# A change to a kernel

A Trainium2 kernel in raw Bass. Each change is traced through the code before it is run; then its result is given, and at the end why.

## The inputs

The reference program's inputs, by name, type and shape:

~~~text
x: float32 [1024, 512]
src: int32 [32768]
dst: int32 [32768]
L0_gnn_weight: float32 [512, 512]
L0_gnn_bias: float32 [512]
L0_ffn_Wg: float32 [512, 8]
L0_ffn_bg: float32 [8]
L0_ffn_W1: float32 [8, 512, 256]
L0_ffn_b1: float32 [8, 256]
L0_ffn_W2: float32 [8, 256, 512]
L0_ffn_b2: float32 [8, 512]
L0_ffn_Ws1: float32 [512, 256]
L0_ffn_bs1: float32 [256]
L0_ffn_Ws2: float32 [256, 512]
L0_ffn_bs2: float32 [512]
L1_gnn_weight: float32 [8, 512, 512]
L1_gnn_bias: float32 [512]
L1_ffn_weight: float32 [512, 512]
~~~

## The kernel

This version passes the check below. Parts that the changes do not touch are left out, as marked.

~~~python
from contextlib import ExitStack
import concourse.bass as bass
from concourse import mybir
F32 = mybir.dt.float32
F32R = mybir.dt.float32r
BF16 = mybir.dt.bfloat16
I32 = mybir.dt.int32
U32 = mybir.dt.uint32
ALU = mybir.AluOpType
ACT = mybir.ActivationFunctionType
AX_X = mybir.AxisListType.X
ABSMAX = bass.bass_isa.ReduceOp.absmax
MAX = bass.bass_isa.ReduceOp.max
P = 128
N = 1024
D = 512
NB = N // P
KD = D // P
# ... lines 19 to 22 left out
NW = N // WD
SH = P // WD
SL = N // SH
# ... lines 26 to 28 left out
DPT = N // TILES
# ... lines 30 to 40 left out
HALVES = N // 512
# ... lines 42 to 45 left out
TOP = 2
CHUNKS = TOP * NB
BLKS = (TOP * N + NR * (P - 1)) // P
PARKED = 2
BR = 64
XS, YS = 3, 2
# ... lines 52 to 60 left out
    return e if e < PARKED else e + 3
def turn_bank(i, m):
    return (4 if i == 0 else 6) + m % 2
def build(nc, x_in, src_in, dst_in, w0_in, bias0_in, wg_in, bg_in, w1_in, b1_in, bs1_in, w2_in, b2_in,
          wc_in, bias1_in, wf_in, out):
    ctx = ExitStack()
    with ctx:
        base = (nc.sbuf_base + 31) // 32 * 32
        def at(name, shape, dt, offset):
            return nc.alloc_sbuf_tensor_at(name, shape, dt, offset=base + int(offset * KB))
        def sem(name):
            return ctx.enter_context(nc.semaphore(name))
        AT = at("AT", [P, NB, N], F32R, 0)
        xT_hi = at("xT_hi", [P, KD, N], F32R, 32)
        xT_lo = at("xT_lo", [P, KD, N], F32R, 48)
        x = at("x", [P, NB, D], F32, 64)
        U = 80
        xh = at("xh", [P, 2, D], F32, 200)
        ident = at("ident", [P, P], F32, 204)
        identb = at("identb", [P, P], BF16, 204.5)
        stats = at("stats", [P, NB, 6], F32, 204.75)
        meanvar = at("meanvar", [P, 4, NB, 2], F32, 205)
        veps = at("veps", [P, 4, NB], F32, 205.25)
        rstd = at("rstd", [P, 4, NB], F32, 205.375)
        shift = veps
        nhalf = at("nhalf", [P, NB], F32, 205.5)
        chosen = at("chosen", [P, CHUNKS + 1, NR], BF16, 205.5625)
        degs = at("degs", [P, 8, NB], F32, 205.875)
        bs1T = at("bs1T", [P, FB], F32, 206.125)
        few = at("few", [P, 32], F32, 206.25)
        (mult_max, mult_max_all, w_amax, w_amax_all, w_scale, w_unscale, x_amax, x_amax_all) = \
            (few[:, c:c + 1] for c in range(8))
        block_maxs = few[:, 8:8 + NB]
        x_scale, x_unscale, out_scale = (few[:, c:c + 1] for c in (16, 17, 18))
        last_ends = few[:, 19:21]
        last_norm = few[:, 21:23]
        most_before = few[:, 23:24]
        smallest = few[:, 24:25]
        bigflag = at("bigflag", [1, 1], I32, 206.375)
        wg_hilo = at("wg_hilo", [P, KD, 16], F32R, 206.5)
        wg_raw = at("wg_raw", [P, KD, 8], F32, 206.75)
        bgb = at("bgb", [P, 8], F32, 206.875)
        onecol = at("onecol", [P, 2], F32R, 206.9375)
        earlier = at("earlier", [P, P], BF16, 207)
        starts = at("starts", [P, 4, 2 * NR], F32, 207.25)
        onesb = at("onesb", [P, 2], BF16, 206.15625)
# ... lines 107 to 114 stand in the diff
        B = at("B", [P, NB, N], BF16, U + 32)
        y = at("y", [P, NB, D], F32, U + 48)
        y_hi = at("y_hi", [P, NB, D], F32R, U + 0)
        y_lo = at("y_lo", [P, NB, D], F32R, U + 16)
        w0_raw = at("w0_raw", [P, KD, D], F32, U + 96)
        w0_hi = at("w0_hi", [P, KD, D], F32R, U + 104)
        w0_lo = at("w0_lo", [P, KD, D], F32R, U + 112)
        src_i = at("src_i", [P, 2 * P], I32, U + 0)
        dst_i = at("dst_i", [P, 2 * P], I32, U + 1)
        shi_i = at("shi_i", [P, 2 * P], I32, U + 2)
        slo_i = at("slo_i", [P, 2 * P], I32, U + 3)
        joint = at("joint", [P, 2 * P], F32, U + 4)
        slo = at("slo", [P, 2 * P], F32, U + 5)
        rel = at("rel", [P, TILES], BF16, 28)
        sT = at("sT", [P, TILES], BF16, 28.5)
        jconst = at("jconst", [P, RC, 2], BF16, 29)
        tbase = at("tbase", [P, TILES], F32, 30)
        zerob = at("zerob", [P, P], BF16, 31)
        wbase = at("wbase", [P, NW], F32, 31.25)
        tilemm_i = at("tilemm_i", [P, 2, 2], I32, 31.5)
        tilemm = at("tilemm", [P, 2, 2], F32, 31.5625)
        tileno = at("tileno", [P, 2, 2], F32, 31.625)
        off = at("off", [P, 4], F32, 31.6875)
        offall = at("offall", [1, 1], F32, 31.75)
        unsorted = at("unsorted", [1, 1], I32, 31.8125)
        bias0 = at("bias0", [P, D], F32, U + 94)
        at_stage = at("at_stage", [P, AT_RING, 512], F32, U + 96)
        oh_rows = [at(f"oh_rows{i}", [P, TG // 2, RC, 2], BF16, U + 64 + 6 * i) for i in range(3)]
        oh_cols = [at(f"oh_cols{i}", [P, TG // 2, SL, 2], BF16, U + 82 + 4 * i) for i in range(3)]
        sF = at("sF", [P, TILES], F32, U + 76)
        jT = at("jT", [P, TILES], F32, U + 77)
        oh_row = at("oh_row", [P, RING, 2, P], BF16, U + 64)
        oh_col = at("oh_col", [P, RING, 2, SL], BF16, U + 66)
        iotab = at("iotab", [P, P], BF16, U + 68)
        diag = at("diag", [P, 2, P], F32, U + 69)
        pairmm = at("pairmm", [P, 2], F32, U + 70)
        wstart = at("wstart", [NW, 2], F32, U + 70.0625)
        ones_w = at("ones_w", [P, NW], F32, U + 70.125)
        tri = at("tri", [NW, NW + 1], F32, U + 70.5)
        iotap = at("iotap", [NW, 2, PAIRS], F32, U + 71)
        wmask = at("wmask", [NW, 2, PAIRS], F32, U + 72)
        wsel = at("wsel", [NW, 2, PAIRS], F32, U + 73)
        wcol = at("wcol", [NW, 4], F32, U + 74)
        tabf = at("tabf", [1, NW + 1], F32, U + 74.25)
        tab = at("tab", [1, 2 * NW + 1], I32, U + 75)
        W = at("W", [P, place(NR - 1) + 1, 4 * KD * F], F32R, 0)
        exp_raw = [at(f"exp_raw{e}", [P, 2 * KD * F], F32, 16 * place(e) + 8) for e in range(NR)]
        ws1_raw = at("ws1_raw", [P, KD, F], F32, U + 116)
        ws2_raw = at("ws2_raw", [P, FB, D], F32, 60)
        h_raw = at("h_raw", [P, FB, N], F32, U + 104)
        ws1_hi = at("ws1_hi", [P, KD, F], F32R, U + 112)
        ws1_lo = at("ws1_lo", [P, KD, F], F32R, U + 116)
        h_hi = at("h_hi", [P, FB, N], F32R, U + 96)
        h_lo = at("h_lo", [P, FB, N], F32R, U + 104)
        xrows = at("xrows", [P, NB, D], F32, U + 48)
        b12_raw = at("b12_raw", [BR, F + D], F32, U + 32)
        b12 = at("b12", [BR, F + D], F32R, 200)
        to_row = at("to_row", [P, BLKS], U32, 203)
# ... lines 173 to 175 left out
        picks = at("picks", [BR, BLKS + 1], F32R, 203.875)
        xs = at("xs", [P, XS, D], F32, 32)
        xb_hi = at("xb_hi", [P, 2, D], F32R, 38)
        xb_lo = at("xb_lo", [P, 2, D], F32R, 42)
        hb = at("hb", [P, 2, F], F32, 46)
        hb_hi = at("hb_hi", [P, 2, F], F32R, 48)
        hb_lo = at("hb_lo", [P, 2, F], F32R, 50)
        yb = at("yb", [P, YS, D], F32, 52)
        ws2_hi = at("ws2_hi", [P, FB, D], F32R, 56)
        ws2_lo = at("ws2_lo", [P, FB, D], F32R, 60)
        mixed = [at(f"mixed{c}", [P, NB, D], F32, U + 48 + 16 * c) for c in range(TOP)]
        T = U + 80
        oh_slot = at("oh_slot", [P, CHUNKS // 2, P, 2], BF16, T)
        in_blk = at("in_blk", [P, CHUNKS, BLKS], BF16, T + 4)
        ids = at("ids", [P, CHUNKS, 2, BLKS], BF16, T + 5)
        gate = at("gate", [P, NB, 8], F32, T + 7)
        top8 = at("top8", [P, NB, 8], F32, T + 7.25)
        top8i = at("top8i", [P, NB, 8], U32, T + 7.5)
        topi = at("topi", [P, TOP, NB], F32, T + 7.75)
        pos = at("pos", [P, CHUNKS, NR], F32, T + 8)
        own_pos = at("own_pos", [P, CHUNKS, NR], F32, T + 8.5)
        cnt_i = at("cnt_i", [P, 2, NR], I32, T + 9)
        slot = at("slot", [P, CHUNKS], F32, T + 9.125)
        slot_i = at("slot_i", [P, 3, CHUNKS], I32, T + 9.25)
        slot_b = at("slot_b", [P, 2, CHUNKS], BF16, T + 9.5)
        idf = at("idf", [P, 2, BLKS], F32, T + 9.75)
        begun = at("begun", [BR, BLKS, NR], F32, T + 10)
        begun_n = at("begun_n", [BR, BLKS], F32, T + 11)
        moved = at("moved", [1, BLKS], F32, T + 11.25)
        wc_hi = [at(f"wc_hi{i}", [P, KD, D], F32R, U + (0, 96)[i]) for i in range(2)]
        wc_lo = [at(f"wc_lo{i}", [P, KD, D], F32R, U + (8, 104)[i]) for i in range(2)]
        wc_raw = at("wc_raw", [P, KD, D], F32, U + 112)
        bs = [at(f"b{i}", [P, NB, D], F32, U + 32 - 16 * i) for i in range(2)]
        c_hi = [at("c_hi0", [P, NB, D], F32R, U + 48), at("c_hi1", [P, NB, D], F32R, 64)]
        c_lo = [at("c_lo0", [P, NB, D], F32R, U + 64), at("c_lo1", [P, NB, D], F32R, U + 80)]
        xr = at("xr", [P, NB, D], F32, 64)
        bias1 = at("bias1", [P, D], F32, U + 80)
        deg_row = at("deg_row", [1, N], F32, U + 92)
        xhT = at("xhT", [P, KD, N], F32, U + 32)
        xq = at("xq", [P, KD, N], BF16, U + 84)
        wq = at("wq", [P, KD, D], BF16, U + 0)
        qtmp_w = [[at(f"qtmp_w{c}{n}", [P, 1, D], F32, U + 4 + 6 * c + 2 * n) for n in range(3)] for c in range(2)]
        qtmp_x = [[at(f"qtmp_x{c}{n}", [P, KD, 2 * P], F32, U + (4, 48)[c] + 4 * n) for n in range(3)] for c in range(2)]
        scaled_out = at("scaled_out", [P, ADDED_BY_DMA, D], F32, U + 60)
        amax_wide = at("amax_wide", [P, P], F32, U + 68)
        bank = [ctx.enter_context(nc.psum_tensor(f"bank{i}", [P, 512], F32)) for i in range(8)]
# ... lines 222 to 228 stand in the diff
        small_ld = sem("small_ld")
        bias0_ld = sem("bias0_ld")
        consts = sem("consts")
        w0_split = sem("w0_split")
        wg_split = sem("wg_split")
        wg_hi_done = sem("wg_hi_done")
        idx_rows = sem("idx_rows")
        idx_turned = sem("idx_turned")
        idx_kept = sem("idx_kept")
        off_ready = sem("off_ready")
        off_row = sem("off_row")
        path_ready = sem("path_ready")
        slow_consts = sem("slow_consts")
        diag_ready = sem("diag_ready")
        index_rows = sem("index_rows")
        wcol_ready = sem("wcol_ready")
        tab_ready = sem("tab_ready")
        first_rows = sem("first_rows")
        oh_ready = sem("oh_ready")
        oh_used = sem("oh_used")
        win_done = sem("win_done")
        win_kept = sem("win_kept")
        at_done = sem("at_done")
        at_kept = sem("at_kept")
        at_stored = [sem(f"at_stored{i}") for i in range(AT_RING)]
        bt_done = sem("bt_done")
        s_rows = sem("s_rows")
        s_ready = sem("s_ready")
        y_done = sem("y_done")
        y_kept = sem("y_kept")
        dinv0_ready = sem("dinv0_ready")
        y_hi_ready = sem("y_hi_ready")
        y_lo_ready = sem("y_lo_ready")
        xb_ready = sem("xb_ready")
        gcn_done = sem("gcn_done")
        gcn_kept = sem("gcn_kept")
        ln_var = sem("ln_var")
        ln_rstd = sem("ln_rstd")
        ln_norm = sem("ln_norm")
        ln_turned = sem("ln_turned")
        ln_hi = sem("ln_hi")
        ln_lo = sem("ln_lo")
        iota_kept = sem("iota_kept")
        rows_stored = sem("rows_stored")
        gates_done = sem("gates_done")
        chosen_ready = sem("chosen_ready")
# ... lines 275 to 308 left out
        scattered = [sem(f"scattered{i}") for i in range(YS)]
# ... lines 310 to 362 left out
        def _(sp):
# ... lines 364 to 391 left out
            for row in (0, BR // 2):
# ... lines 393 to 412 left out
            def load_cheb(s):
                sp.wait_ge(wchi_done, s)
                sp.wait_ge(wclo_done, s)
                src = wc_in[s] if isinstance(s, int) else wc_in[bass.ds(s, 1), :, :].rearrange("e a b -> (e a) b")
# ... lines 417 to 423 left out
            for i in range(YS):
                sp.wait_ge(scattered[i], 16 * ((BLKS - i + YS - 1) // YS))
            for m in range(NB):
                for c in range(TOP):
                    sp.dma_start(mixed[c][:, m, :], y_dram[c * N + m * P:c * N + (m + 1) * P, :]).then_inc(x_ld[m], 16)
# ... lines 429 to 432 left out
                load_cheb(s)
            sp.wait_ge(wchi_done, KC)
            sp.wait_ge(wclo_done, KC)
            sp.dma_start(wc_raw[:, :, :], wf_in.rearrange("(k p) n -> p k n", p=P)).then_inc(wc_ld, 16)
            sp.wait_ge(spilled, 16 * NB)
            sp.wait_ge(prop_done, (KC - 2) * NB)
            sp.dma_start(xr[:, :, :], x_spill).then_inc(x_back, 16)
            sp.dma_start(bias1[:, :], bias1_in.partition_broadcast(P)).then_inc(bias1_ld, 16)
            for m in range(ADDED_BY_DMA):
                sp.wait_ge(b_done, NB * (KC - 1) + m + 1)
                sp.dma_start(out[m * P:(m + 1) * P, :], bs[1][:, m, :]).then_inc(residual_stored, 16)
            for m in range(ADDED_BY_DMA, NB):
                sp.wait_ge(out_ready, m - ADDED_BY_DMA + 1)
                sp.dma_start(out[m * P:(m + 1) * P, :], bs[1][:, m, :]).then_inc(stored, 16)
            sp.wait_ge(residual_stored, 16 * ADDED_BY_DMA)
            sp.wait_ge(out_added, 16 * ADDED_BY_DMA)
            sp.wait_ge(stored, 16 * (NB - ADDED_BY_DMA))
        @block.gpsimd
        def _(pool):
            steps = [0]
            def link(ins):
                steps[0] += 1
                ins.then_inc(pool_step, 1)
                pool.wait_ge(pool_step, steps[0])
            def iota(out_ap, pattern, base, channel, done):
                nc.gpsimd.iota(out_ap, pattern, base=base, channel_multiplier=channel,
                               allow_small_or_imprecise_dtypes=True).then_inc(done, 1)
            iota(tileno[:, :, :], [[0, 2], [DPT, 2]], 0, 2 * DPT, consts)
            link(nc.gpsimd.memset(ident[:, :], 0.0))
            nc.gpsimd.affine_select(out=ident[:, :], in_=ident[:, :], compare_op=ALU.not_equal, fill=1.0, base=0,
                                    pattern=[[-1, P]], channel_multiplier=1).then_inc(consts, 1)
            iota(tbase[:, :], [[DPT * SH, TILES]], -BELOW * SH, 0, consts)
            iota(jconst[:, :, :], [[1, RC], [0, 2]], 0, 0, consts)
            nc.gpsimd.memset(zerob[:, :], 0.0).then_inc(consts, 1)
            iota(wbase[:, :], [[P, NW]], 0, 0, consts)
            nc.gpsimd.memset(nhalf[:, :], -0.5).then_inc(consts, 1)
            iota(iota8[:, :], [[1, 8]], 0, 0, consts)
            nc.gpsimd.memset(smallest, 1e-12).then_inc(consts, 1)
            nc.gpsimd.memset(onecol[:, :].bitcast(F32), 1.0).then_inc(consts, 1)
            pool.wait_ge(consts, 10)
            nc.gpsimd.tensor_copy(identb[:, :], ident[:, :]).then_inc(consts, 1)
            link(nc.gpsimd.memset(earlier[:, :], 1.0))
            nc.gpsimd.affine_select(out=earlier[:, :], in_=earlier[:, :], compare_op=ALU.is_ge, fill=0.0, base=-1,
                                    pattern=[[1, P]], channel_multiplier=-1).then_inc(consts, 1)
            nc.gpsimd.memset(chosen[:, :, :], 0.0).then_inc(consts, 1)
            nc.gpsimd.memset(starts[:, :, :], 0.0).then_inc(consts, 1)
# ... lines 479 to 484 stand in the diff
            with pool.If(other > 0):
                pool.wait_ge(first_rows, 1)
                pool.sem_inc(oh_used, RING)
                iota(iotab[:, :], [[1, P]], 0, 0, slow_consts)
                iota(wstart[:, 0:1], [[0, 1]], 0, WD, slow_consts)
                iota(wstart[:, 1:2], [[0, 1]], WD, WD, slow_consts)
                nc.gpsimd.memset(ones_w[:, :], 1.0).then_inc(slow_consts, 1)
                iota(iotap[:, 0, :], [[1, PAIRS]], PAIRS, 0, slow_consts)
                iota(iotap[:, 1, :], [[1, PAIRS]], 1, 0, slow_consts)
                nc.gpsimd.memset(tri[:, :], 1.0).then_inc(slow_step, 1)
                pool.wait_ge(slow_step, 1)
                nc.gpsimd.affine_select(out=tri[:, :], in_=tri[:, :], compare_op=ALU.is_ge, fill=0.0, base=-1,
                                        pattern=[[1, NW + 1]], channel_multiplier=-1).then_inc(slow_consts, 1)
            def ln_rows(i, m):
                pool.wait_ge(ln_var, NB * i + m + 1)
                link(nc.gpsimd.tensor_scalar(veps[:, i, m:m + 1], meanvar[:, i, m, 1:2], EPS, None, ALU.add))
                link(nc.gpsimd.tensor_tensor(rstd[:, i, m:m + 1], veps[:, i, m:m + 1], nhalf[:, 0:1], ALU.pow))
                nc.gpsimd.tensor_scalar(shift[:, i, m:m + 1], meanvar[:, i, m, 0:1], rstd[:, i, m:m + 1], -1.0,
                                        ALU.mult, ALU.mult).then_inc(ln_rstd, 1)
            def split_lo(out_lo, raw, hi, done):
                nc.gpsimd.tensor_tensor(out_lo, raw, hi.bitcast(F32), ALU.subtract).then_inc(done, 1)
            def x_biased(m):
                pool.wait_ge(ln_norm, m + 1)
                nc.gpsimd.tensor_tensor(x[:, m, :], x[:, m, :], bias0[:, :], ALU.add).then_inc(xb_ready, 1)
            for m in range(NB):
                ln_rows(0, m)
            pool.wait_ge(wg_hi_done, 1)
            split_lo(wg_hilo[:, :, 8:16], wg_raw[:, :, :], wg_hilo[:, :, 0:8], wg_split)
            pool.wait_ge(bias0_ld, 16)
            pool.wait_ge(win_done, NG - 2)
            for m in range(NB - 3):
                x_biased(m)
            for m in range(NB):
                pool.wait_ge(s_rows, m + 1)
                d = S[:, m, m * P:(m + 1) * P]
                link(nc.gpsimd.tensor_scalar(degs[:, DEG0, m:m + 1], degs[:, ROWSUM, m:m + 1], 1.0, None, ALU.add))
                nc.gpsimd.tensor_tensor(degs[:, DINV0, m:m + 1], degs[:, DEG0, m:m + 1], nhalf[:, 0:1], ALU.pow).then_inc(dinv0_ready, 1)
                nc.gpsimd.tensor_tensor(d, d.bitcast(F32), ident[:, :], ALU.add).then_inc(s_ready, 1)
                if 2 <= m < 5:
                    x_biased(m + 3)
            pool.wait_ge(s_rows, NB)
            nc.gpsimd.memset(b12_raw[:, :], 0.0).then_inc(b12_zero, 1)
            for m in range(NB):
                ln_rows(1, m)
            def gather(b):
                if b >= XS:
                    pool.wait_ge(xb_turned, b - XS + 1)
                nc.gpsimd.indirect_dma_start(xs[:, b % XS, :], None, x_dram, bass.IndirectOffsetOnAxis(from_row[:, b:b + 1], 0))\
# ... lines 533 to 540 stand in the diff
            for b in range(XS):
                gather(b)
            for b in range(BLKS):
                if b + XS < BLKS:
                    gather(b + XS)
                scatter(b)
            def cheb_lo(s, i):
                pool.wait_ge(wchi_done, s + 1)
                split_lo(wc_lo[i][:, :, :], wc_raw[:, :, :], wc_hi[i][:, :, :], wclo_done)
            for m in range(NB):
                ln_rows(2, m)
            pool.wait_ge(deg1_kept, 1)
            nc.gpsimd.tensor_tensor(degs[:, DINV1, :], degs[:, DEG1, :], nhalf[:, :], ALU.pow).then_inc(deg1_pow, 1)
            pool.wait_ge(dinv1_ready, 1)
            cheb_lo(1, 1)
            pool.wait_ge(shared_done, NB)
            nc.gpsimd.memset(bs[1][:, :, :], 0.0).then_inc(b_zero, 1)
            with pool.Fori(0, 3) as t:
                for i in range(2):
                    cheb_lo(2 * t + i + 2, i)
            pool.wait_ge(x_back, 16)
            pool.wait_ge(bias1_ld, 16)
            def xr_biased(m):
                nc.gpsimd.tensor_tensor(xr[:, m, :], xr[:, m, :], bias1[:, :], ALU.add).then_inc(xr_ready, 1)
            for m in range(3):
                xr_biased(m)
            pool.wait_ge(wamax, 1)
            nc.gpsimd.partition_all_reduce(w_amax_all, w_amax, P, ABSMAX).then_inc(wamax_all, 1)
            for m in range(NB):
                if m + 3 < NB:
                    xr_biased(m + 3)
                ln_rows(3, m)
            pool.wait_ge(residual_stored, 16 * ADDED_BY_DMA)
            for m in range(ADDED_BY_DMA):
                pool.wait_ge(fp8_scaled, m + 1)
                nc.gpsimd.dma_start(out[m * P:(m + 1) * P, :], scaled_out[:, m, :], accum_op=ALU.add).then_inc(out_added, 16)
        @block.scalar
        def _(act):
            def copy(out_ap, in_ap, done, scale=1.0):
                nc.scalar.activation(out_ap, in_ap, ACT.Copy, scale=scale).then_inc(done, 1)
            def normalise(i, m, rows):
                act.wait_ge(ln_rstd, NB * i + m + 1)
                if m >= 2 and i != 1:
                    act.wait_ge(ln_turned, NB * i + m - 1)
                    if i == 3:
                        act.wait_ge(block_amax, m - 1)
                nc.scalar.activation(normed(i, m), rows, ACT.Identity, bias=shift[:, i, m:m + 1],
# ... lines 588 to 752 left out
        def _(dve):
# ... lines 754 to 756 left out
            def link(ins):
                chain[1] += 1
                ins.then_inc(dve_step[chain[0]], 1)
                dve.wait_ge(dve_step[chain[0]], chain[1])
# ... lines 761 to 774 left out
            nc.vector.scalar_tensor_tensor(joint[:, :], dst_i[:, :], float(SH), shi_i[:, :], ALU.mult, ALU.add).then_inc(idx_rows, 1)
            nc.vector.tensor_copy(slo[:, :], slo_i[:, :]).then_inc(idx_rows, 1)
            dve.wait_ge(consts, 1)
            link(nc.vector.scalar_tensor_tensor(tilemm[:, :, :], tilemm_i[:, :, :], 1.0, tileno[:, :, :],
                                                ALU.mult, ALU.subtract))
            nc.vector.tensor_reduce(off[:, 0:1], tilemm[:, 1, :], AX_X, ALU.max)
            link(nc.vector.tensor_reduce(off[:, 1:2], tilemm[:, 0, :], AX_X, ALU.min))
            nc.vector.tensor_scalar(off[:, 2:3], off[:, 0:1], float(REACH - 1 - BELOW), None, ALU.subtract)
            link(nc.vector.tensor_scalar(off[:, 3:4], off[:, 1:2], -1.0, -float(BELOW), ALU.mult, ALU.add))
# ... lines 784 to 786 left out
            dve.wait_ge(consts, 3)
# ... lines 788 to 794 left out
            dve.wait_ge(consts, 4)
# ... lines 796 to 826 left out
            def general_path():
# ... lines 828 to 832 left out
                link(nc.vector.tensor_reduce(pairmm[:, 1:2], dst_i[:, :], AX_X, ALU.max))
                for c in range(2):
                    nc.vector.tensor_scalar(diag[:, c, :], ident[:, :], pairmm[:, c:c + 1], None, ALU.mult).then_inc(diag_ready, 1)
                dve.wait_ge(index_rows, 1)
                link(nc.vector.tensor_scalar(wmask[:, 0, :], bank[3][0:NW, 0:PAIRS], wstart[:, 1:2], None, ALU.is_lt))
                link(nc.vector.scalar_tensor_tensor(wmask[:, 1, :], bank[3][0:NW, PAIRS:2 * PAIRS], wstart[:, 0:1],
                                                    wmask[:, 0, :], ALU.is_ge, ALU.mult))
                nc.vector.scalar_tensor_tensor(wsel[:, 0, :], wmask[:, 1, :], -float(PAIRS), iotap[:, 0, :], ALU.mult, ALU.add)
                link(nc.vector.tensor_tensor(wsel[:, 1, :], wmask[:, 1, :], iotap[:, 1, :], ALU.mult))
                nc.vector.tensor_reduce(wcol[:, 0:1], wsel[:, 0, :], AX_X, ALU.min)
                link(nc.vector.tensor_reduce(wcol[:, 1:2], wsel[:, 1, :], AX_X, ALU.max))
                link(nc.vector.tensor_scalar(wcol[:, 2:3], wcol[:, 0:1], float(PAIRS - 1), None, ALU.min))
                link(nc.vector.tensor_tensor(wcol[:, 3:4], wcol[:, 1:2], wcol[:, 2:3], ALU.subtract))
                nc.vector.tensor_scalar(wcol[:, 3:4], wcol[:, 3:4], 1.0, None, ALU.max).then_inc(wcol_ready, 1)
                dve.wait_ge(index_rows, 2)
                link(nc.vector.tensor_copy(tabf[:, :], bank[3][0:1, 0:NW + 1]))
                nc.vector.tensor_copy(tab[:, 0:NW + 1], tabf[:, :]).then_inc(tab_ready, 1)
                nc.vector.tensor_tensor(tab[:, NW + 1:2 * NW + 1], bank[3][0:1, P:P + NW], tabf[:, 0:NW], ALU.subtract).then_inc(tab_ready, 1)
                dve.wait_ge(tab_ready, 2)
                for kt in range(NB):
                    for w in range(2 * WG * kt, 2 * WG * (kt + 1)):
                        first = dve.value_load(tab[0:1, w:w + 1], min_val=0, max_val=NW * PAIRS)
                        after = dve.value_load(tab[0:1, w + 1:w + 2], min_val=1, max_val=NW * PAIRS)
                        shift = dve.value_load(tab[0:1, NW + 1 + w:NW + 2 + w])
                        with dve.Fori(first, after) as v:
                            dve.wait_ge(oh_used, v + 1)
                            slot = v & (RING - 1)
                            for h in range(2):
                                tile = (v + shift) * 2 + h
                                nc.vector.tensor_scalar(oh_row[:, bass.ds(slot, 1), h, :], iotab[:, :].rearrange("p (a n) -> p a n", a=1),
                                                        wbase[:, w:w + 1], jT[:, bass.ds(tile, 1)], ALU.add, ALU.is_equal)
                                last = nc.vector.tensor_scalar(oh_col[:, bass.ds(slot, 1), h, :], iotab[:, :].rearrange("p (a n) -> p a n", a=1),
                                                               sF[:, bass.ds(tile, 1)], None, ALU.is_equal)
                            last.then_inc(oh_ready, 1)
                    if kt + 1 < NB:
                        first_stats(kt + 1)
                    if kt == 0:
                        w0_low()
                    if kt:
                        turn_lo(0, kt - 1)
            dve.wait_ge(path_ready, 1)
            other = dve.value_load(unsorted[0:1, 0:1], min_val=0, max_val=1)
            with dve.If(other < 1):
                new_chain()
                sorted_path()
            with dve.Else():
# ... lines 879 to 885 stand in the diff
                    nc.vector.tensor_copy(spread[:, :, :], jconst[:, 0:P, :]).then_inc(iota_kept, 1)
                if m < NB:
                    if m == NB - 1:
                        dve.wait_ge(xb_ready, NB)
                    dve.wait_ge(bt_done, m + 1)
                    nc.vector.scalar_tensor_tensor(S[:, m, :], B[:, m, :], 1.0, bank[BT_BANKS[m % 4]][:, :].bitcast(BF16), ALU.mult, ALU.max,
                                                   accum_out=degs[:, ROWSUM, m:m + 1]).then_inc(s_rows, 1)
                if m == 0:
                    turn_lo(0, NB - 1)
                if m:
                    dve.wait_ge(y_hi_ready, m)
                    nc.vector.scalar_tensor_tensor(y_lo[:, m - 1, :], y[:, m - 1, :], degs[:, DINV0, m - 1:m], y_hi[:, m - 1, :].bitcast(F32),
                                                   ALU.mult, ALU.subtract).then_inc(y_lo_ready, 1)
            def expert_lo(e, k):
                dve.wait_ge(exp_hi_done, e + 1)
                part = slice(k * KD * F, (k + 1) * KD * F)
                raw, lo, hi = exp_raw[e][:, part], W[:, place(e), 2 * KD * F:][:, part], W[:, place(e), 0:2 * KD * F][:, part]
                op = nc.vector.tensor_tensor(lo, raw, hi.bitcast(F32), ALU.subtract)
                if k == 1:
                    op.then_inc(exp_lo_done, 1)
            for m in range(NB + 2):
                if m < NB:
                    dve.wait_ge(gcn_done, m + 1)
                    nc.vector.scalar_tensor_tensor(x[:, m, :], bank[GCN_BANKS[m % 4]][:, :], degs[:, DINV0, m:m + 1], x[:, m, :],
                                                   ALU.mult, ALU.add).then_inc(gcn_kept, 1)
                    dve.wait_ge(gcn_kept, m + 1)
                    ln_stats(1, m, x[:, m, :])
                if m == 3:
                    dve.wait_ge(ws_hi_done, 1)
                    nc.vector.tensor_tensor(ws1_lo[:, :, :], ws1_raw[:, :, :], ws1_hi[:, :, :].bitcast(F32), ALU.subtract)\
                        .then_inc(ws_lo_done, 1)
                if 4 <= m < 6:
                    expert_lo(0, m - 4)
                if m == 6:
                    dve.wait_ge(b12_hi_done, 1)
                    nc.vector.tensor_tensor(b12[BR // 2:, :], b12_raw[BR // 2:, :], b12[BR // 2:, :].bitcast(F32), ALU.subtract)\
                        .then_inc(b12_ready, 1)
                if m >= 2:
                    turn_lo(1, m - 2)
            def wide(ap, n):
                return ap.rearrange("p (a o) -> p a o", o=1).broadcast_to([ap.shape[0], ap.shape[1], n])
            def tall(ap, n):
                return ap.rearrange("p (o a) -> p o a", o=1).broadcast_to([ap.shape[0], n, ap.shape[1]])
            dve.wait_ge(gates_done, NB)
            logits = bank[2][:, 0:16 * NB].rearrange("p (m c) -> p m c", m=NB)
            link(nc.vector.tensor_tensor(gate[:, :, :], logits[:, :, 0:8], tall(bgb[:, :], NB), ALU.add))
            link(nc.vector.tensor_tensor(gate[:, :, :], logits[:, :, 8:16], gate[:, :, :], ALU.add))
            for m in range(NB):
                last = nc.vector.max(top8[:, m, :], gate[:, m, :])
            link(last)
            for m in range(NB):
                last = nc.vector.max_index(top8i[:, m, :], top8[:, m, :], gate[:, m, :])
            link(last)
            link(nc.vector.tensor_copy(topi[:, :, :], top8i[:, :, 0:TOP].rearrange("p m c -> p c m")))
            experts = topi[:, :, :].rearrange("p c m -> p (c m)")
            nc.vector.tensor_tensor(chosen[:, 0:CHUNKS, :], wide(experts, NR), tall(iota8[:, :], CHUNKS), ALU.is_equal).then_inc(chosen_ready, 1)
            nc.vector.tensor_tensor(pair[:, 0, :], top8[:, :, 1], top8[:, :, 0], ALU.subtract).then_inc(topdiff, 1)
            dve.wait_ge(ranked, 1)
            link(nc.vector.tensor_scalar(cnt_i[:, 0, :], bank[1][:, CHUNKS * NR:(CHUNKS + 1) * NR], float(P - 1), None, ALU.add))
            link(nc.vector.tensor_scalar(cnt_i[:, 1, :], cnt_i[:, 0, :], P.bit_length() - 1, None, ALU.logical_shift_right))
            link(nc.vector.tensor_scalar(starts[:, 0, NR:], cnt_i[:, 1, :], 1.0, None, ALU.max))
            for n in range(3):
                link(nc.vector.tensor_tensor(starts[:, n + 1, NR:], starts[:, n, NR:], starts[:, n, NR - 2 ** n:2 * NR - 2 ** n], ALU.add))
            first_blk = starts[:, 3, NR - 1:2 * NR - 1]
            ranks = bank[1][:, 0:CHUNKS * NR].rearrange("p (j e) -> p j e", e=NR)
            link(nc.vector.scalar_tensor_tensor(pos[:, :, :], tall(first_blk, CHUNKS), float(P), ranks, ALU.mult, ALU.add))
            link(nc.vector.tensor_tensor(own_pos[:, :, :], pos[:, :, :], chosen[:, 0:CHUNKS, :], ALU.mult))
            link(nc.vector.tensor_reduce(slot[:, :], own_pos[:, :, :], AX_X, ALU.add))
            link(nc.vector.tensor_copy(slot_i[:, 0, :], slot[:, :]))
            nc.vector.tensor_scalar(slot_i[:, 1, :], slot_i[:, 0, :], P - 1, None, ALU.bitwise_and)
            link(nc.vector.tensor_scalar(slot_i[:, 2, :], slot_i[:, 0, :], P.bit_length() - 1, None, ALU.logical_shift_right))
            link(nc.vector.tensor_copy(slot_b[:, :, :], slot_i[:, 1:3, :]))
            link(nc.vector.tensor_tensor(in_blk[:, :, :], wide(slot_b[:, 1, :], BLKS), tall(spread[:, 0:BLKS, 0], CHUNKS), ALU.is_equal))
            nc.vector.tensor_scalar(ids[:, :, 0, :], in_blk[:, :, :], number[:, 0:1], None, ALU.mult)
            nc.vector.tensor_tensor(ids[:, :, 1, :], in_blk[:, :, :], wide(spread[:, 0:CHUNKS, 0], BLKS), ALU.mult)
            pairs = [P, CHUNKS // 2, P, 2]
            nc.vector.tensor_tensor(oh_slot[:, :, :, :], slot_b[:, 0, :].rearrange("p (t o h) -> p t o h", o=1, h=2).broadcast_to(pairs),
                                    spread[:, :, :].rearrange("p (o n) h -> p o n h", o=1).broadcast_to(pairs), ALU.is_equal).then_inc(onehots_ready, 1)
            nc.vector.tensor_tensor(begun[:, :, :], wide(spread[0:BR, 0:BLKS, 0], NR), tall(first_blk[0:BR, :], BLKS), ALU.is_ge)
            nc.vector.tensor_scalar(number_i[:, 1:2], number_i[:, 0:1], BR // 2 - 1, None, ALU.bitwise_and)
# ... lines 966 to 972 stand in the diff
            link(nc.vector.tensor_reduce(begun_n[:, :], begun[:, :, :], AX_X, ALU.add))
            link(nc.vector.tensor_scalar(expert[:, 0:BLKS], begun_n[:, :], 1.0, None, ALU.subtract))
            nc.vector.tensor_scalar(picks[:, :], expert[:, :], number_mod[0:BR, 0:1], None, ALU.is_equal)
            link(nc.vector.tensor_scalar(moved[:, :], expert[0:1, 0:BLKS], float(PARKED), 3.0, ALU.is_ge, ALU.mult))
            nc.vector.tensor_tensor(places[:, :], expert[0:1, 0:BLKS], moved[:, :], ALU.add).then_inc(places_ready, 1)
            def block_lo(b):
                dve.wait_ge(xb_hi_done, b + 1)
                nc.vector.tensor_tensor(xb_lo[:, b % 2, :], bank[6 + b % 2][:, :], xb_hi[:, b % 2, :].bitcast(F32), ALU.subtract).then_inc(xb_lo_done, 1)
            def block_out(b):
                dve.wait_ge(yb_done, b + 1)
                if b >= YS:
                    dve.wait_ge(scattered[b % YS], 16 * (b // YS))
                nc.vector.tensor_copy(yb[:, b % YS, :], bank[1 + b % 2][:, :]).then_inc(yb_kept, 1)
            def shared_lo(j):
                dve.wait_ge(hhi_done, j + 1)
                f, cols = j % FB, slice(j // FB * 512, j // FB * 512 + 512)
                nc.vector.tensor_tensor(h_lo[:, f, cols], h_raw[:, f, cols], h_hi[:, f, cols].bitcast(F32), ALU.subtract).then_inc(hlo_done, 1)
            def block_max(m):
                return nc.vector.tensor_reduce(block_maxs[:, m:m + 1], AT[:, m, :].bitcast(F32), AX_X, ALU.max)
            def cheb_lo(k):
                dve.wait_ge(wchi_done, 1)
                ks = slice(k * KD // 2, (k + 1) * KD // 2)
                return nc.vector.tensor_tensor(wc_lo[0][:, ks, :], wc_raw[:, ks, :], wc_hi[0][:, ks, :].bitcast(F32), ALU.subtract)
            for k in range(2):
                expert_lo(1, k)
            block_lo(0)
            for k in range(2):
                expert_lo(2, k)
            block_lo(1)
            for b in range(BLKS):
                if b + 2 < BLKS:
                    block_lo(b + 2)
                if b:
                    block_out(b - 1)
                dve.wait_ge(hb_hi_done, b + 1)
                nc.vector.tensor_tensor(hb_lo[:, b % 2, :], bank[4 + b % 2][:, 0:F], hb_hi[:, b % 2, :].bitcast(F32), ALU.subtract).then_inc(hb_lo_done, 1)
                if b + 3 < NR:
                    for k in range(2):
                        expert_lo(b + 3, k)
                if b == NR:
                    dve.wait_ge(topexp, 1)
                    link(nc.vector.tensor_scalar(pair[:, 2, :], pair[:, 1, :], 1.0, None, ALU.add))
                    link(nc.vector.reciprocal(pair[:, 3, :], pair[:, 2, :]))
                    link(nc.vector.tensor_tensor(pair[:, 4, :], pair[:, 1, :], pair[:, 3, :], ALU.mult))
                if NR < b <= NR + 4:
                    shared_lo(b - NR - 1)
# ... lines 1019 to 1031 left out
            def shared_out(m):
                dve.wait_ge(shared_done, m + 1)
                nc.vector.scalar_tensor_tensor(x[:, m, :], bank[4 + m % 2][:, :], 0.5, x[:, m, :], ALU.mult, ALU.add).then_inc(x_summed, 1)
# ... lines 1035 to 1043 left out
            nc.vector.tensor_scalar(bigflag[0:1, 0:1], mult_max_all[0:1, :], float(EXACT), None, ALU.is_gt).then_inc(big_ready, 1)
            for m in range(NB + 2):
                if m < NB:
                    dve.wait_ge(x_ld[m], 16 * (1 + TOP))
                    dve.wait_ge(x_summed, m + 1)
                    for c in range(TOP):
                        last = nc.vector.scalar_tensor_tensor(x[:, m, :], mixed[c][:, m, :], pair[:, 3 + c, m:m + 1], x[:, m, :], ALU.mult, ALU.add)
# ... lines 1051 to 1060 left out
            def propagate(s, m, i, factor, banks=4):
                dve.wait_ge(prop_done, NB * (s - 1) + m + 1)
                dve.wait_ge(xw_taken, NB * s + m + 1)
                return nc.vector.scalar_tensor_tensor(bs[i][:, m, :], bank[4 + m % banks][:, :], degs[:, factor, m:m + 1], bs[i][:, m, :],
                                                      ALU.mult, ALU.add).then_inc(b_done, 1)
            def scaled_lo(s, m, i):
                dve.wait_ge(chi_done, NB * s + m + 1)
                nc.vector.scalar_tensor_tensor(c_lo[i][:, m, :], bs[i][:, m, :], degs[:, DINV1, m:m + 1], c_hi[i][:, m, :].bitcast(F32),
                                               ALU.mult, ALU.subtract).then_inc(clo_done, 1)
            def degrees():
# ... lines 1071 to 1074 left out
                link(nc.vector.tensor_tensor(degs[:, DINV1, :], degs[:, DINV1, :], degs[:, DEG_POS, :], ALU.mult))
                nc.vector.tensor_scalar(degs[:, M2_DINV1, :], degs[:, DINV1, :], -2.0, None, ALU.mult)
                nc.vector.tensor_scalar(degs[:, NEG_DINV1, :], degs[:, DINV1, :], -1.0, None, ALU.mult).then_inc(dinv1_ready, 1)
# ... lines 1078 to 1099 left out
            def round_pair(pair_no, stages, outs, values, tmp, done, ready, ready_count):
                for stage_no in stages:
                    for c in range(2):
# ... lines 1103 to 1110 left out
                        if stage_no == 1:
                            op = nc.vector.tensor_scalar(mags[:, :, :], exps[:, :, :], 2.0 ** -6, MAGIC, ALU.max, ALU.mult)
# ... lines 1113 to 1118 left out
            def scale_of(amax_all, scale, guarded):
                link(nc.vector.tensor_scalar(guarded, amax_all, 1e-12, None, ALU.max))
                link(nc.vector.reciprocal(scale, guarded))
                return nc.vector.tensor_scalar(scale, scale, FP8_MAX, None, ALU.mult)
# ... lines 1123 to 1142 left out
            def x_magics(c):
# ... lines 1144 to 1147 left out
                nc.vector.tensor_scalar(mags, exps, 2.0 ** -6, MAGIC, ALU.max, ALU.mult).then_inc(x_step, 1)
# ... lines 1149 to 1202 left out
            nc.vector.tensor_scalar(x_scale, x_scale, FP8_MAX, None, ALU.mult).then_inc(xscale_ready, 1)
            dve.wait_ge(xscale_ready, 1)
            link(nc.vector.reciprocal(x_unscale, x_scale))
            nc.vector.tensor_tensor(out_scale, x_unscale, w_unscale, ALU.mult).then_inc(xscale_ready, 1)
# ... lines 1207 to 1217 left out
            for m in range(ADDED_BY_DMA, NB):
                dve.wait_ge(fp8_done, m + 1)
                nc.vector.scalar_tensor_tensor(bs[1][:, m, :], bank[m][:, :], out_scale, bs[1][:, m, :],
                                               ALU.mult, ALU.add).then_inc(out_ready, 1)
        @block.tensor
        def _(pe):
# ... lines 1224 to 1244 left out
            pe.wait_ge(consts, 5)
# ... lines 1246 to 1268 left out
            def turn_B(m):
                if m == 0:
                    pe.wait_ge(consts, 11)
# ... lines 1272 to 1308 left out
            def general_path():
# ... lines 1310 to 1316 left out
                for kt in range(NB):
                    for g in (2 * kt, 2 * kt + 1):
                        if g >= 3:
                            pe.wait_ge(win_kept, 2 * (g - 2))
                        for q in range(WG):
# ... lines 1322 to 1326 left out
                            with pe.Fori(first, after) as v:
                                pe.wait_ge(oh_ready, v + 1)
                                slot = v & (RING - 1)
                                for h in range(2):
                                    last = mm(sums, oh_col[:, bass.ds(slot, 1), h, :], oh_row[:, bass.ds(slot, 1), h, :], False, False)
# ... lines 1332 to 1423 left out
            def weights(where, layer, part, n):
                width = (F, D)[layer]
                first = part * 2 * KD * F + layer * KD * F + n * width
                return W[:, bass.ds(where, 1), first:first + width]
            def block_hidden(b, where):
# ... lines 1429 to 1438 left out
                t.append((picks[:, b:b + 1].broadcast_to([BR, P]), b12[:, 0:F]))
# ... lines 1440 to 1447 left out
            def block_out(b, where):
# ... lines 1449 to 1457 left out
                t.append((picks[:, b:b + 1].broadcast_to([BR, P]), b12[:, F:]))
# ... lines 1459 to 1479 left out
            for m in range(NB):
# ... lines 1481 to 1490 left out
                t.append((picks[:, BLKS:BLKS + 1].broadcast_to([BR, P]), b12[:, F:]))
# ... lines 1492 to 1562 left out
def kernel(x, src, dst, L0_gnn_weight, L0_gnn_bias, L0_ffn_Wg, L0_ffn_bg, L0_ffn_W1, L0_ffn_b1,
# ... lines 1564 to 1588 left out
    aps = [nc.dram_tensor(n, a.shape, mybir.dt.from_np(a.dtype), kind="ExternalInput").ap() for n, a in arrays.items()]
    out = nc.dram_tensor("out", [N, D], F32, kind="ExternalOutput").ap()
# ... lines 1591 to 1593 left out
~~~

## The check

Each version is built for the chip and then run in the instruction-level simulator with its race detector on. The run must end, and the outputs must be finite and agree with the reference within bounds. A version can fail by a data race, a semaphore race, a deadlock, NaN or inf, wrong values, a read of memory that it has not written, or a refusal by the build. The simulator fills memory that was never written with NaN and refuses most reads of bytes that still belong to an earlier tile.

## Change 1, to the kernel above

~~~diff
--- before.py
+++ after.py
@@ -107,8 +107,9 @@
         number = at("number", [P, 1], F32, 206.1875)
         number_i = at("number_i", [P, 2], I32, 206.21875)
         number_mod = at("number_mod", [P, 1], F32, 206.40625)
+        spare_row = at("spare_row", [P, BLKS], F32, 207.75)
         pair = at("pair", [P, 5, NB], F32, 207.5)
-        expert = at("expert", [BR, BLKS + 1], F32, 207.6875)
+        expert = at("expert", [BR, BLKS + 1], F32, 207.65625)
         iota8 = at("iota8", [P, 8], F32, 206.90625)
         A = at("A", [P, NB, N], F32, U + 0)
         S = at("S", [P, NB, N], F32R, U + 64)
@@ -222,7 +223,7 @@
         x_spill = nc.dram_tensor("x_spill", [P, NB, D], F32, kind="Internal").ap()
         at_dram = nc.dram_tensor("at_dram", [P, NB, N], F32, kind="Internal").ap()
         x_dram = nc.dram_tensor("x_dram", [N, D], F32, kind="Internal").ap()
-        y_dram = nc.dram_tensor("y_dram", [TOP * N, D], F32, kind="Internal").ap()
+        y_dram = nc.dram_tensor("y_dram", [TOP * N + BLKS * P, D], F32, kind="Internal").ap()
         edges_in = sem("edges_in")
         x_ld = [sem(f"x_ld{m}") for m in range(NB)]
         w0_ld = sem("w0_ld")
@@ -479,6 +480,7 @@
             nc.gpsimd.memset(onesb[:, :], 1.0).then_inc(consts, 1)
             nc.gpsimd.memset(expert[:, :], float(NR)).then_inc(consts, 1)
             iota(number[:, :], [[0, 1]], 1, 1, consts)
+            iota(spare_row[:, :], [[P, BLKS]], TOP * N + 1, 1, consts)
             iota(number_i[:, 0:1], [[0, 1]], 0, 1, consts)
             pool.wait_ge(path_ready, 1)
             other = pool.value_load(unsorted[0:1, 0:1], min_val=0, max_val=1)
@@ -533,8 +535,7 @@
                     .then_inc(gathered[b % XS], 16)
             def scatter(b):
                 pool.wait_ge(yb_kept, b + 1)
-                nc.gpsimd.indirect_dma_start(y_dram, bass.IndirectOffsetOnAxis(to_row[:, b:b + 1], 0), yb[:, b % YS, :], None,
-                                             bounds_check=TOP * N - 1, oob_is_err=False).then_inc(scattered[b % YS], 16)
+                nc.gpsimd.indirect_dma_start(y_dram, bass.IndirectOffsetOnAxis(to_row[:, b:b + 1], 0), yb[:, b % YS, :], None).then_inc(scattered[b % YS], 16)
             pool.wait_ge(rows_stored, 16 * NB)
             pool.wait_ge(h_done, 4)
             pool.wait_ge(ids_ready, 1)
@@ -879,7 +880,7 @@
                 new_chain()
                 general_path()
             new_chain()
-            dve.wait_ge(consts, 18)
+            dve.wait_ge(consts, 19)
             for m in range(NB + 1):
                 if m == 1:
                     dve.wait_ge(ln_turned, NB)
@@ -966,7 +967,7 @@
             dve.wait_ge(ids_done, 1)
             link(nc.vector.tensor_copy(idf[:, 1, :], bank[2][:, 0:BLKS]))
             link(nc.vector.scalar_tensor_tensor(idf[:, 0, :], bank[2][:, BLKS:2 * BLKS], float(P), idf[:, 1, :], ALU.mult, ALU.add))
-            link(nc.vector.tensor_scalar(idf[:, 1, :], idf[:, 0, :], 0.5, float(2 ** 20), ALU.is_lt, ALU.mult))
+            link(nc.vector.scalar_tensor_tensor(idf[:, 1, :], idf[:, 0, :], 0.5, spare_row[:, :], ALU.is_lt, ALU.mult))
             link(nc.vector.scalar_tensor_tensor(to_row[:, :], idf[:, 0, :], 1.0, idf[:, 1, :], ALU.subtract, ALU.add))
             nc.vector.tensor_scalar(from_row[:, :], to_row[:, :], N - 1, None, ALU.bitwise_and).then_inc(ids_ready, 1)
             nc.vector.tensor_copy(number_mod[:, :], number_i[:, 1:2])
~~~

### Trace

1. The diff, hunk by hunk.
 - SBUF: new `spare_row` [P, BLKS] F32 at 207.75 KiB; `expert` moves from 207.6875 to 207.65625.
 - DRAM: `y_dram` grows from TOP * N rows to TOP * N + BLKS * P rows.
 - Pool: one more `iota` on `consts`, between `number` and `number_i`.
 - Pool `scatter`: `bounds_check=TOP * N - 1, oob_is_err=False` goes; `to_row`, `yb` and `scattered` stay.
 - DVE: the `consts` wait goes from 18 to 19.
 - DVE: `idf[:, 1, :]` is now the flag times `spare_row` instead of the flag times 2**20.

2. Sizes. N = 1024, P = 128, NB = 8. The lines defining NR and F are left out, but `gate` has 8 columns, `tall(iota8[:, :], CHUNKS)` is compared against NR columns, and `starts` [P, 4, 2 * NR] fills 207.25 to 207.5 when NR is 8. So NR = 8, CHUNKS = 16 and BLKS = (2048 + 8 * 127) // 128 = 3064 // 128 = 23.

3. Does the moved `expert` run into `pair`? `pair` is 5 * 8 * 4 = 160 bytes from byte 212480, ending at 212640. The new `expert` starts at 207.65625 * 1024 = 212640 and holds 24 * 4 = 96 bytes, ending at 212736. `spare_row` starts at 207.75 * 1024 = 212736 and holds 92 bytes, ending at 212828. The three touch without overlapping, and each start is a multiple of 32. `starts` ends at 212480. The high transient tensors, such as `ws1_raw` at U + 116 = 196 KiB with `wc_raw` and `w0_lo` at 192 KiB, end at 200 KiB. No printed tensor shares these bytes.

4. Is there room at the top? The Trainium skill's SBUF page gives about 208 KiB usable on trn2, or 212992 bytes. The old top was 212672 + 96 = 212768; the new one is 212828, or 212832 rounded to 32. That leaves 160 bytes for `base`, where 224 were left before. The value of `nc.sbuf_base` is not printed. Growth is 64 bytes; only a base that left less than that free before would turn a fitting kernel into one that does not. This remains a small open risk.

5. Does the semaphore count agree? Increments on `consts` in order: `tileno` 1, `ident` 2, `tbase` 3, `jconst` 4, `zerob` 5, `wbase` 6, `nhalf` 7, `iota8` 8, `smallest` 9, `onecol` 10, `identb` 11, `earlier` 12, `chosen` 13, `starts` 14, `onesb` 15, `expert` 16, `number` 17, `spare_row` 18, `number_i` 19. The old total was 18 and the old wait 18; now both are 19. The printed smaller waits (1, 3, 4, 5, 10, 11) name increments before the insertion, so their meaning stays. Any wait in the left-out lines for at most 17 is likewise unchanged.

6. Who writes `spare_row` before it is read? Only the Pool `iota`, over [P, 23], all partitions and columns. DVE passes `dve.wait_ge(consts, 19)` before its S loop, far ahead of the ids section. Waiting for the full total covers every increment, so the completion order of Pool instructions does not matter. The same wait orders the `expert` memset, at its new address, before DVE writes `expert[:, 0:BLKS]`; the last column keeps 8.0 for `picks`.

7. Are the new values right? `iota(spare_row, [[P, BLKS]], TOP * N + 1, 1)` gives 2049 + 128 * b + p. For b = 0, p = 0 it is 2049; for b = 11, p = 64 it is 3521; for b = 22, p = 127 it is 4992. All are exact in fp32. `number` is p + 1, and `idf[:, 0, :]` is 128 * j + p + 1 for an occupied slot and 0 for an empty one. Occupied: the flag is 0, so `to_row` = 128 * j + p, from 0 to 2047. Empty: the flag is 1, so `to_row` = 0 - 1 + 2049 + 128 * b + p = 2048 + 128 * b + p, from 2048 to 4991.

8. With `bounds_check=TOP * N - 1, oob_is_err=False` gone, can a row fall outside `y_dram`? It has 2048 + 23 * 128 = 4992 rows, with last index 4991. The largest empty row is exactly 4991. An off-by-one in the base is ruled out by the subtraction of 1 in the next instruction.

9. Do two writes meet in DRAM? The DMA page of the Trainium skill says destination indices within one indirect scatter must be unique. Within block b the empty rows are 2048 + 128 * b + p, distinct by p; occupied rows are distinct assignments below 2048. Across blocks the spare ranges are separate: b = 0 has 2048..2175, b = 1 has 2176..2303, b = 22 has 4864..4991. So three scatters in flight do not write one row twice. A shared dummy row would have collided, but none is used.

10. The gather side: `from_row` = `to_row` & 1023. An empty slot formerly gave 1023; now it gives (128 * b + p) & 1023, always within 0..1023. `x_dram` has 1024 rows, all stored before `pool.wait_ge(rows_stored, 16 * NB)`. The data are finite, and repeated source rows are reads only. Results of empty slots land in rows the combining step never loads: `mixed` reads `c * N + m * P` up to row 2047.

11. Are the DVE operands legal and ordered? `scalar_tensor_tensor` reads `idf[:, 0, :]` and `spare_row`, both SBUF F32 [P, 23] starting at partition 0, so no quadrant mismatch arises. The preceding instruction that writes `idf[:, 0, :]` is linked, and the new one is linked before `to_row` is computed. The number of `link` calls is unchanged.

12. Does `scatter` still guard the reuse of `yb`? It waits for `yb_kept` and increments `scattered[b % YS]` by 16. For b = 2, DVE had no reuse to wait for; at b = 22, slot 1, it waits for 16 * 11, the scatters 1, 4, ..., 19. SP's final waits are 128, 128 and 112 for blocks 0, 1 and 2 modulo 3. Those totals equal 8, 8 and 7 scatters, so the `mixed` loads follow all writes.

13. Weighing. The riskiest new access is the scatter of empty slots. It is closed by `y_dram` having `TOP * N + BLKS * P` rows and by `spare_row` being distinct per p and b. The count, addresses and ordering also close; what remains is the unprinted base at the top of SBUF. The forecast is that the version passes.

Verdict before the run: it passes the check (chance of passing: 91 in 100).

### Result

The version passed the check. It also gave the right result on a Trainium2 chip.

## Why change 1 passed

A near version failed with a data race:

~~~text
RaceCondition: Single-core race (core 0)
WRITE(y_dram) without proper synchronization with prior op WRITE(y_dram) that updates scattered0 to 176, but this WRITE only waited on scattered0 >= 160. Both are SDMA packets (numbered per (queue, engine) ring, over the whole run, in the order their producers registered them): prior is packet #43 on SWDGE queue 0 (qPoolDynamic) engine 6; current is packet #44 on SWDGE queue 0 (qPoolDynamic) engine 6: same ring (engine 6), but no packet from #43 up to (not including) #44 carries DMB or WB, and a bit on the later packet itself orders nothing before it. Remedy: DMB or WB on the earlier packet (o [cut]
[cut]
~~~

From that version to this one:

~~~diff
--- before.py
+++ after.py
@@ -108,7 +108,7 @@
         number_i = at("number_i", [P, 2], I32, 206.21875)
         number_mod = at("number_mod", [P, 1], F32, 206.40625)
-        number_pad = at("number_pad", [P, 1], F32, 206.4375)
+        spare_row = at("spare_row", [P, BLKS], F32, 207.75)
         pair = at("pair", [P, 5, NB], F32, 207.5)
-        expert = at("expert", [BR, BLKS + 1], F32, 207.6875)
+        expert = at("expert", [BR, BLKS + 1], F32, 207.65625)
         iota8 = at("iota8", [P, 8], F32, 206.90625)
         A = at("A", [P, NB, N], F32, U + 0)
@@ -224,5 +224,5 @@
         at_dram = nc.dram_tensor("at_dram", [P, NB, N], F32, kind="Internal").ap()
         x_dram = nc.dram_tensor("x_dram", [N, D], F32, kind="Internal").ap()
-        y_dram = nc.dram_tensor("y_dram", [TOP * N + P, D], F32, kind="Internal").ap()
+        y_dram = nc.dram_tensor("y_dram", [TOP * N + BLKS * P, D], F32, kind="Internal").ap()
         edges_in = sem("edges_in")
         x_ld = [sem(f"x_ld{m}") for m in range(NB)]
@@ -481,5 +481,5 @@
             nc.gpsimd.memset(expert[:, :], float(NR)).then_inc(consts, 1)
             iota(number[:, :], [[0, 1]], 1, 1, consts)
-            iota(number_pad[:, :], [[0, 1]], TOP * N + 1, 1, consts)
+            iota(spare_row[:, :], [[P, BLKS]], TOP * N + 1, 1, consts)
             iota(number_i[:, 0:1], [[0, 1]], 0, 1, consts)
             pool.wait_ge(path_ready, 1)
@@ -968,5 +968,5 @@
             link(nc.vector.tensor_copy(idf[:, 1, :], bank[2][:, 0:BLKS]))
             link(nc.vector.scalar_tensor_tensor(idf[:, 0, :], bank[2][:, BLKS:2 * BLKS], float(P), idf[:, 1, :], ALU.mult, ALU.add))
-            link(nc.vector.tensor_scalar(idf[:, 1, :], idf[:, 0, :], 0.5, number_pad[:, 0:1], ALU.is_lt, ALU.mult))
+            link(nc.vector.scalar_tensor_tensor(idf[:, 1, :], idf[:, 0, :], 0.5, spare_row[:, :], ALU.is_lt, ALU.mult))
             link(nc.vector.scalar_tensor_tensor(to_row[:, :], idf[:, 0, :], 1.0, idf[:, 1, :], ALU.subtract, ALU.add))
             nc.vector.tensor_scalar(from_row[:, :], to_row[:, :], N - 1, None, ALU.bitwise_and).then_inc(ids_ready, 1)
~~~

Empty slots are now written to DRAM instead of being dropped, so two scatters still in flight could have hit the same row. `spare_row` holds 2049 + 128 * b + p. The flag multiply and the subtraction of 1 send an empty slot to row 2048 + 128 * b + p. Rows run from 2048 to 4991, inside a `y_dram` of 2048 + 23 * 128 = 4992 rows, and no two blocks share one.

In the near version `number_pad` gave only 2049 + p, so every block's empty slot at partition p went to row 2048 + p. `XS, YS = 3, 2` makes two `yb` buffers. `block_out(b)` waits only for `scattered[b % YS]` to reach `16 * (b // YS)`, which protects the `yb` slot and does not order a scatter behind the one just before it.

Scatter 20 raises scattered0 to 176, while the 160 waited for covers the even scatters 0, 2, ..., 18. The message names no blocks; likely the pair is scatters 20 and 21. It names two WRITE(y_dram) packets on one SWDGE ring with nothing ordering them. The Trainium skill's DMA page agrees that sharing an engine and queue does not order the writes of two DMAs. Disjoint rows remove the need for an order. The final SP waits, 192 and 176, put the `mixed` loads after all scatters.

The trace in hindsight. Step 9 decided it: spare ranges separate per block, and a shared dummy row would have collided. It has one false count, "three scatters in flight": YS is 2, and `yb` reuse allows two.
Step 12 gets most of its numbers wrong, as if YS were 3. "For b = 2, DVE had no reuse to wait for": it waits for scattered0 >= 16. "at b = 22, slot 1": slot 0, whose 16 * 11 covers scatters 0, 2, ..., 20, where the trace has "1, 4, ..., 19". "128, 128 and 112" and "8, 8 and 7": two waits, 192 and 176, for 12 and 11 scatters.
Step 2 inferred NR from printed lines. The result settles step 4's doubt about room at the top of SBUF.

To carry over. When an indirect scatter stops dropping unused slots and writes them to spare DRAM rows, check that those rows are distinct within one DMA and also across every scatter that can be in flight together, since with two or more buffers the buffer-reuse waits do not order neighbouring scatters.
